# A change to a kernel

A Trainium2 kernel in raw Bass. Each change is traced through the code before it is run; then its result is given, and at the end why.

## The inputs

From the reference program:

~~~python
kernel_name = 'mk_sandwich_d1_jaxref_r8_e66c07'
~~~

The reference program's inputs, by name, type and shape:

~~~text
L0_attn_x: float32 [16, 256, 128]
L0_attn_ln_g: float32 [128]
L0_attn_ln_b: float32 [128]
L0_attn_W_h: float32 [128, 512]
L0_attn_b_h: float32 [512]
L0_attn_W_qk: float32 [128, 128]
L0_attn_b_qk: float32 [128]
L0_attn_os_gamma: float32 [4, 128]
L0_attn_os_beta: float32 [4, 128]
L0_attn_rel_emb: float32 [32, 1]
L0_attn_W_out: float32 [256, 128]
L0_attn_b_out: float32 [128]
L0_ffn_w1_w: float32 [512, 128]
L0_ffn_w1_s: float32 [512]
L0_ffn_w2_w: float32 [512, 128]
L0_ffn_w2_s: float32 [512]
L0_ffn_h1_w: float32 [512, 512]
L0_ffn_h1_s: float32 [512]
L0_ffn_h2_w: float32 [512, 512]
L0_ffn_h2_s: float32 [512]
L0_ffn_w3_w: float32 [128, 512]
L0_ffn_w3_s: float32 [128]
~~~

## The kernel

This version passes the check below. Parts that the changes do not touch are left out, as marked.

~~~python
from contextlib import ExitStack
import numpy as np
import concourse.bass as bass
from concourse import mybir
P = 128
DIM = 128
HID = 256
FFN = 512
TOKENS = 4096
ROW = 256
GROUP = 32
CHUNK = 512
CHUNKS = TOKENS // CHUNK
TILES = CHUNK // P
ROWS = CHUNK // ROW
KF = FFN // P
KH = HID // P
# ... lines 18 to 25 left out
FFN_COLS = W3 + KF * DIM
# ... lines 27 to 29 left out
C_LNG, C_LNB, C_BG, C_BQK, C_GAMMA, C_BETA = 0, 1, 2, 4, 5, 9
C_S1, C_S2, C_SH1, C_SH2, C_S3 = 13, 17, 21, 25, 29
VEC_COLS = 30
QUAD_Q, LIN_Q, QUAD_K, LIN_K = range(4)
WHOLE = (slice(0, CHUNK), range(TILES), 0)
# ... lines 35 to 44 left out
def build(nc, x, att_w, ffn_w, vectors, bias_v, b_out, rel_emb, one_hot, identity, out):
    ctx = ExitStack()
    with ctx:
        def sb(name, shape, dt=F32):
            return ctx.enter_context(nc.sbuf_tensor(name, shape, dt))
        def sem(name):
            return ctx.enter_context(nc.semaphore(name))
# ... lines 52 to 54 left out
        ffn = sb("ffn", [P, FFN_COLS])
# ... lines 56 to 66 left out
        bias_raw = sb("bias_raw", [BR, HID])
        bias_sum = sb("bias_sum", [BR, HID])
        bias_rnd = sb("bias_rnd", [BR, HID], F32R)
        bias_rows = sb("bias_rows", [P, HID], F32R)
# ... lines 71 to 78 left out
        x_in = sb("x_in", [P, TILES, DIM])
        x_in1 = sb("x_in1", [P, TILES, DIM])
        x_res = sb("x_res", [P, TILES, DIM])
        x_norm = sb("x_norm", [P, TILES, DIM])
        x_norm_b = sb("x_norm_b", [P, TILES, DIM])
        x_hat = sb("x_hat", [P, TILES, DIM])
        xt_hi = sb("xt_hi", [P, CHUNK], F32R)
# ... lines 86 to 97 stand in the diff
        x1 = sb("x1", [P, TILES, DIM])
        x1_hat = sb("x1_hat", [P, TILES, DIM])
        x1_res = sb("x1_res", [P, TILES, DIM])
# ... lines 101 to 108 left out
        att_g = gelu_t[:, 0:2, :].rearrange("p m n -> p (m n)")[:, 0:WOUT]
        g1_hi = sb("g1_hi", [P, KF, CHUNK], F32R)
        g1_lo = sb("g1_lo", [P, KF, CHUNK], F32R)
# ... lines 112 to 117 stand in the diff
        bn = {n: sb(f"bn_{n}", [P, TILES, 6]) for n in NORMS}
        mv = {n: sb(f"mv_{n}", [P, TILES, 2]) for n in NORMS}
        arg = {n: sb(f"arg_{n}", [P, 2 * TILES]) for n in NORMS}
        rstd = {n: sb(f"rstd_{n}", [P, 2 * TILES]) for n in NORMS}
        bank = [ctx.enter_context(nc.psum_tensor(f"bank{b}", [P, CHUNK], F32)) for b in range(8)]
        B_LAST, B_V, B_GATE, B_SIM, B_TURN, B_TURN1, B_TOK = 0, (1, 2), (4, 5), 5, 6, 0, 7
        B_SAME, B_OTHER = 6, 3
# ... lines 125 to 127 left out
        vec_in, att_in, x_loaded, res_loaded = sem("vec_in"), sem("att_in"), sem("x_loaded"), sem("res_loaded")
        x1_loaded = sem("x1_loaded")
        rel_in, ident_in, bout_in, bias_in = sem("rel_in"), sem("ident_in"), sem("bout_in"), sem("bias_in")
        ffn_in = [sem(f"ffn_in{p}") for p in range(len(FFN_PIECES))]
        out_w_in = sem("out_w_in")
        out_free = sem("out_free")
        waits_passed = sem("waits_passed")
        consts_set, att_scaled, att_rounded, att_split = (
            sem("consts_set"), sem("att_scaled"), sem("att_rounded"), sem("att_split"))
        lnb_set, bias_ps, bias_added, bias_split = sem("lnb_set"), sem("bias_ps"), sem("bias_added"), sem("bias_split")
        rel_ps, rel_row_set, rel_bias_in, gqk_set = (
            sem("rel_ps"), sem("rel_row_set"), sem("rel_bias_in"), sem("gqk_set"))
        ffn_hi_in = [sem(f"ffn_hi_in{p}") for p in range(len(FFN_PIECES))]
        lo_summed, lo_ps, lo_total_set, exact_flag_set = (
            sem("lo_summed"), sem("lo_ps"), sem("lo_total_set"), sem("exact_flag_set"))
        bn_done = {n: sem(f"bn_done_{n}") for n in bn}
        mv_done = {n: sem(f"mv_done_{n}") for n in bn}
        arg_done = {n: sem(f"arg_done_{n}") for n in bn}
        rstd_done = {n: sem(f"rstd_done_{n}") for n in bn}
        x_normed, x_hat_set, norm_b_set = sem("x_normed"), sem("x_hat_set"), sem("norm_b_set")
        xt_ps, xt_hi_set, xt_lo_set = sem("xt_ps"), sem("xt_hi_set"), sem("xt_lo_set")
        qk_ps, v_ps, gate_ps = sem("qk_ps"), sem("v_ps"), sem("gate_ps")
# ... lines 150 to 155 stand in the diff
            sem("proj_ps"), sem("y_att_set"), sem("y_hat_set"), sem("x1_set"), sem("x1_hat_set"))
        x1_kept, x1t_ps, x1t_hi_set, x1t_lo_set = (
            sem("x1_kept"), sem("x1t_ps"), sem("x1t_hi_set"), sem("x1t_lo_set"))
        w1_ps, w2_ps, silu_set = sem("w1_ps"), sem("w2_ps"), sem("silu_set")
# ... lines 160 to 165 stand in the diff
        out_chunks = out.rearrange("(c t p) d -> c p t d", p=P, t=TILES)
        def col(c, n=1):
            return vec[:, c:c + n]
        def cols(t):
            return slice(t * P, (t + 1) * P)
        def flat(buffer):
            return buffer[:, :, :].rearrange("p t d -> p (t d)")
        def follows_another(i):
            return not (isinstance(i, int) and i == 0)
        def x_norm_of(i):
            if not follows_another(i):
                return "x0", 0, x_res
            return "x", i - 1, x_in1 if isinstance(i, int) and i == 1 else x_in
        def qk_bank(i):
            return B_OTHER if isinstance(i, int) and i == 1 else B_TOK
        def sim_bank(i):
            return (B_TOK, B_SAME0)[i] if isinstance(i, int) and i < 2 else B_SIM
        def same_bank(i):
            return B_SAME if follows_another(i) else B_SAME0
# ... lines 185 to 188 left out
        def _(sp):
            def load_x(i):
                if not isinstance(i, int):
                    sp.wait_ge(x_hat_set, i)
                    sp.wait_ge(x_normed, i)
                sp.dma_start(x_in[:, :, :], x_chunks[i]).then_inc(x_loaded, 16)
            def load_residual(i):
                if follows_another(i):
                    sp.wait_ge(x1_set, i)
                sp.dma_start(x_res[:, :, :], x_chunks[i]).then_inc(res_loaded, 16)
            def store(f):
# ... lines 200 to 205 stand in the diff
            sp.dma_start(ident[:, :], identity).then_inc(ident_in, 16)
            sp.dma_start(x_in1[:, :, :], x_chunks[1]).then_inc(x1_loaded, 16)
            sp.dma_start(att[:, WOUT:ATT_COLS], att_w[:, WOUT:ATT_COLS]).then_inc(out_w_in, 16)
            for p, (a, b) in enumerate(FFN_PIECES):
                sp.dma_start(ffn[:, a:b], ffn_w[:, a:b]).then_inc(ffn_in[p], 16)
            load_x(2)
            with sp.Fori(1, CHUNKS - 2) as i:
# ... lines 213 to 219 left out
            for f, (s, tiles, b) in HALVES:
                sp.wait_ge(out_ready, f + 1)
                sp.dma_start(out_chunks[CHUNKS - 1][:, tiles[0]:tiles[-1] + 1, :],
                             y_out[:, tiles[0]:tiles[-1] + 1, :]).then_inc(out_free, 16)
            sp.wait_ge(out_free, 16 * (CHUNKS + 2))
        @block.tensor
        def _(pe):
            def turn_x_hat(i):
                pe.wait_ge(x_hat_set, i + 1)
                for t in range(TILES):
                    last = pe.transpose(bank[B_TURN][:, cols(t)], x_hat[:, t, :], ident[:, :])
                last.then_inc(xt_ps, 1)
            def project_qk(i, bank_is_free=False):
# ... lines 233 to 235 left out
                ps = bank[qk_bank(i)][:, :]
# ... lines 237 to 242 left out
                pe.matmul(ps, att_hi[:, w], xt_lo[:, :], start=False, stop=True).then_inc(qk_ps, 1)
            def project_v(i, tiles=range(TILES)):
                w = slice(WV, WV + HID)
                for t in tiles:
                    ps = bank[B_V[t // 2]][:, (t % 2) * HID:(t % 2 + 1) * HID]
# ... lines 248 to 250 left out
                    last = pe.matmul(ps, ones_r[:, :], bias_rows[:, :], start=False, stop=True)
                    if t % 2:
                        last.then_inc(v_ps, 1)
            def project_gate(i, blocks=range(KH)):
                for k in blocks:
                    if k == KH - 1 and sim_bank(i) == B_GATE[k]:
                        pe.wait_ge(sim_biased, i + 1)
                    ps = bank[B_GATE[k]][:, :]
                    w = slice(WG + k * P, WG + (k + 1) * P)
                    pe.matmul(ps, att_hi[:, w], xt_hi[:, :], start=True, stop=False)
                    pe.matmul(ps, att_hi[:, w], xt_lo[:, :], start=False, stop=False)
                    pe.matmul(ps, att_lo[:, w], xt_hi[:, :], start=False, stop=True).then_inc(gate_ps, 1)
            def similarities(i):
                pe.wait_ge(quad_heads, i + 1)
                for t in range(TILES):
                    last = pe.matmul(bank[sim_bank(i)][:, cols(t)], head_t[:, QUAD_K, cols(t)],
                                     head_t[:, QUAD_Q, cols(t)], start=True, stop=True)
                last.then_inc(sim_ps, 1)
            def linear_scores(i):
                pe.wait_ge(lin_heads, i + 1)
                for t in range(TILES):
                    last = pe.matmul(bank[B_OTHER][:, cols(t)], head_t[:, LIN_K, cols(t)],
                                     head_t[:, LIN_Q, cols(t ^ 1)], start=True, stop=True)
                last.then_inc(other_ps, 1)
                for t in range(TILES):
                    last = pe.matmul(bank[same_bank(i)][:, cols(t)], head_t[:, LIN_K, cols(t)],
# ... lines 277 to 297 stand in the diff
                                         att[:, WOUT + k * DIM:WOUT + (k + 1) * DIM],
                                         start=(k == 0), stop=(k == KH - 1))
                last.then_inc(proj_ps, 1)
            def turn_x1_hat(i):
                pe.wait_ge(x1_hat_set, i + 1)
                for t in range(TILES):
                    last = pe.transpose(bank[turn1_bank(i)][:, cols(t)], x1_hat[:, t, :], ident[:, :])
                last.then_inc(x1t_ps, 1)
            def weigh(ps, at, hi, lo, start, stop, with_lo):
                w = slice(at, at + P)
                if with_lo:
                    pe.matmul(ps, ffn[:, w], hi.bitcast(F32), start=start, stop=False)
                    return pe.matmul(ps, ffn[:, w], lo.bitcast(F32), start=False, stop=stop)
                pe.matmul(ps, ffn_hi[:, w], hi, start=start, stop=False)
                return pe.matmul(ps, ffn_hi[:, w], lo, start=False, stop=stop)
            def gated_layer(f, with_lo, part=WHOLE, blocks=range(KF)):
                s, tiles, b0 = part
                for m in blocks:
                    for at, b, done in ((W1, 2 * m % 4, w1_ps), (W2, 2 * m % 4 + 1, w2_ps)):
                        if m >= 2 and at == W1:
                            pe.wait_ge(silu_set, KF * f + m - 1)
                        if m >= 2 and at == W2:
                            pe.wait_ge(h0_set, KF * f + m - 1)
                        weigh(bank[b0 + b][:, s], at + m * P, x1t_hi[:, s], x1t_lo[:, s], True, True,
                              with_lo).then_inc(done, 1)
# ... lines 323 to 345 left out
            def first_hidden_layer(f, with_lo, part=WHOLE, blocks=range(KF)):
                if 0 in blocks:
                    pe.wait_ge(silu_set, KF * f + KF)
                    pe.wait_ge(h0_set, KF * f + KF - 1)
                hidden_layer(f, H1, h0_hi, h0_lo, h0_hi_set, h0_lo_set, h1_ps, blocks, with_lo, part)
            def second_hidden_layer(f, with_lo, part=WHOLE, blocks=range(KF)):
                hidden_layer(f, H2, g1_hi, g1_lo, g1_hi_set, g1_lo_set, h2_ps, blocks, with_lo, part)
# ... lines 353 to 405 left out
            pe.wait_ge(v_set, 3)
# ... lines 407 to 409 left out
            mix(1)
            keep_busy(WAIT_NORM, B_V[1])
# ... lines 412 to 432 stand in the diff
                    if ahead:
                        project_qk(i + 1)
                    last_layer(f, range(KF - 1), with_lo)
                    if ahead:
                        project_v(i + 1, range(TILES // 2))
                        last_layer(f, [KF - 1], with_lo)
# ... lines 439 to 449 stand in the diff
                (fa, a), (fb, b) = HALVES
                pe.wait_ge(x1t_hi_set, CHUNKS)
                pe.wait_ge(x1t_lo_set, CHUNKS)
                pe.wait_ge(y_att_set, CHUNKS)
                gated_layer(fa, with_lo, a, range(KF // 2))
                last_layer(CHUNKS - 2, [KF - 1], with_lo)
                gated_layer(fa, with_lo, a, range(KF // 2, KF))
                turn_z(CHUNKS - 2, range(TILES), B_LAST_Z)
                gated_layer(fb, with_lo, b, range(1))
                pe.wait_ge(z_copied, 1)
                gated_layer(fb, with_lo, b, range(1, 2))
                first_hidden_layer(fa, with_lo, a, range(KF // 2))
                gated_layer(fb, with_lo, b, range(2, KF))
                first_hidden_layer(fa, with_lo, a, range(KF // 2, KF))
                first_hidden_layer(fb, with_lo, b)
                second_hidden_layer(fa, with_lo, a)
                second_hidden_layer(fb, with_lo, b)
                last_layer(fa, range(KF), with_lo, a)
                last_layer(fb, range(KF), with_lo, b)
# ... lines 469 to 479 left out
        def _(act):
            def activations_qk(i):
                act.wait_ge(qk_ps, i + 1)
                act.activation(qk_t[:, :], bank[qk_bank(i)][:, :], ACT.Silu,
                               bias=bias_gqk[:, KH:KH + 1]).then_inc(qk_set, 1)
            def linear_heads(i):
                act.wait_ge(qk_set, i + 1)
                for h in (LIN_Q, LIN_K):
                    last = act.activation(head_t[:, h, :], qk_t[:, :], ACT.Identity,
                                          bias=col(C_BETA + h), scale=col(C_GAMMA + h))
                last.then_inc(lin_heads, 1)
# ... lines 491 to 496 stand in the diff
                for k in blocks:
                    act.wait_ge(gate_ps, KH * i + k + 1)
                    act.activation(gate_t[:, k, :], bank[B_GATE[k]][:, :], ACT.Silu,
                                   bias=bias_gqk[:, k:k + 1]).then_inc(gate_set, 1)
            def round_x_hat(i):
                act.wait_ge(xt_ps, i + 1)
# ... lines 503 to 510 stand in the diff
                act.activation(scratch[:, a:b], low_halves[:, a:b], ACT.Copy,
                               accum_out=lo_sums[:, p:p + 1]).then_inc(lo_summed, 1)
            def round_x1_hat(i):
                act.wait_ge(x1t_ps, i + 1)
                act.copy(x1t_hi[:, :], bank[turn1_bank(i)][:, :]).then_inc(x1t_hi_set, 1)
            def silu_w1(f, part=WHOLE, blocks=range(KF)):
                s, tiles, b0 = part
                for m in blocks:
                    act.wait_ge(w1_ps, KF * f + m + 1)
                    act.activation(silu_t[:, m, s], bank[b0 + 2 * m % 4][:, s], ACT.Silu,
                                   scale=col(C_S1 + m)).then_inc(silu_set, 1)
            def gelus(f, ps_done, scale, hi, hi_set, part=WHOLE, blocks=range(KF)):
                s, tiles, b0 = part
                for m in blocks:
                    act.wait_ge(ps_done, KF * f + m + 1)
                    act.activation(gelu_t[:, m, s], bank[b0 + m][:, s], ACT.Gelu,
                                   scale=col(scale + m))
                    act.activation(hi[:, m, s], bank[b0 + m][:, s], ACT.Gelu,
                                   scale=col(scale + m)).then_inc(hi_set, 1)
            def scale_z(f, part=WHOLE):
                s, tiles, b0 = part
                act.wait_ge(w3_ps, f + 1)
                act.mul(z_t[:, s], bank[b0 + B_LAST][:, s], col(C_S3)).then_inc(z_set, 1)
# ... lines 534 to 536 left out
            act.activation(unused[:, :], ones[:, :], ACT.Silu)
# ... lines 538 to 541 left out
            for n in range(2):
                last = act.mul(rel_row[:, n * CHUNK:(n + 1) * CHUNK], bank[B_REL[n]][0:1, :], float(DIM) ** 0.5)
            last.then_inc(rel_row_set, 1)
            act.wait_ge(att_scaled, 1)
            act.copy(att_hi[:, :], att_g).then_inc(att_rounded, 1)
            round_x_hat(0)
            act.wait_ge(gqk_set, 1)
            activations_qk(0)
            linear_heads(0)
# ... lines 551 to 556 stand in the diff
            sum_ffn_low(2)
            act.wait_ge(quad_heads, 1)
            activations_qk(1)
            linear_heads(1)
            activations_gate(1, [0])
            sum_ffn_low(3)
            activations_v(1)
            sum_ffn_low(4)
# ... lines 565 to 577 stand in the diff
                gelus(i - 1, h2_ps, C_SH2, g2_hi, g2_hi_set, blocks=[KF - 1])
                if ahead:
# ... lines 580 to 589 stand in the diff
            (fa, a), (fb, b) = HALVES
            silu_w1(fa, a, range(KF // 2))
            scale_z(CHUNKS - 2)
            silu_w1(fa, a, range(KF // 2, KF))
            act.wait_ge(z_tok_ps, CHUNKS - 1)
            act.copy(flat(z_tok), bank[B_LAST_Z][:, :]).then_inc(z_copied, 1)
            silu_w1(fb, b)
            for f, part in HALVES:
                gelus(f, h1_ps, C_SH1, g1_hi, g1_hi_set, part)
            for f, part in HALVES:
                gelus(f, h2_ps, C_SH2, g2_hi, g2_hi_set, part)
# ... lines 601 to 603 left out
        def _(dve):
            def statistics(name, i, tile_of, tiles=range(TILES)):
# ... lines 606 to 609 left out
                dve.sem_inc(waits_passed, 1)
                for t in tiles:
                    last = dve.bn_aggr(mv[name][:, t, :], bn[name][:, t, :])
                last.then_inc(mv_done[name], 1)
            def normalize(name, to, tile_of, done, root=0, tiles=range(TILES)):
# ... lines 615 to 632 left out
            def x_normalize_twice(i):
                name, n, source = x_norm_of(i)
                dve.wait_ge(rstd_done[name], n + 1)
                normalize(name, x_hat, of(source), x_hat_set, root=TILES)
            def x_normalize(i):
                name, n, source = x_norm_of(i)
                if follows_another(i):
                    dve.wait_ge(norm_b_set, i)
                else:
                    dve.wait_ge(rstd_done[name], 2)
                normalize(name, x_norm, of(source), x_normed)
            def low_x_hat(i):
                dve.wait_ge(xt_hi_set, i + 1)
                dve.tensor_tensor(xt_lo[:, :], bank[B_TURN][:, :], xt_hi[:, :].bitcast(F32),
                                  ALU.subtract).then_inc(xt_lo_set, 1)
            def quadratic_heads(i):
                dve.wait_ge(qk_set, i + 1)
                for h in (QUAD_K, QUAD_Q):
                    last = dve.tensor_scalar(head_t[:, h, :], qk_t[:, :], col(C_GAMMA + h),
                                             col(C_BETA + h), ALU.mult, ALU.add)
                last.then_inc(quad_heads, 1)
            def bias_similarities(i):
                dve.wait_ge(sim_ps, i + 1)
                dve.scalar_tensor_tensor(sim_b[:, :, :], bank[sim_bank(i)][:, :].rearrange("p (t q) -> p t q", q=P),
                                         1.0 / GROUP, rel_bias[:, :].unsqueeze(1).broadcast_to([P, TILES, P]),
                                         ALU.mult, ALU.add).then_inc(sim_biased, 1)
            def square_relu(i):
                dve.wait_ge(sim_biased, i + 1)
                dve.scalar_tensor_tensor(flat(attn), flat(sim_b), 0.0, flat(sim_b),
                                         ALU.max, ALU.mult).then_inc(attn_set, 1)
            def weigh_same_tile(i):
                dve.wait_ge(same_ps, i + 1)
# ... lines 665 to 673 stand in the diff
                    dve.tensor_tensor(gated_t[:, k, :], bank[B_GATE[k]][:, :], gate_t[:, k, :],
                                      ALU.mult).then_inc(gated_set, 1)
            def add_x_norm(i):
                dve.wait_ge(proj_ps, i + 1)
                dve.wait_ge(norm_b_set, i + 1)
                dve.tensor_tensor(flat(y_att), bank[B_TOK][:, :], flat(x_norm_b),
# ... lines 680 to 682 left out
            def y_normalize(i):
                dve.wait_ge(rstd_done["att"], i + 1)
                normalize("att", y_hat, of(y_att), y_hat_set)
            def add_x(i):
                dve.wait_ge(y_hat_set, i + 1)
                dve.wait_ge(res_loaded, 16 * i + 16)
                if follows_another(i):
# ... lines 690 to 694 left out
            def x1_normalize(i):
                dve.wait_ge(rstd_done["x1"], i + 1)
                normalize("x1", x1_hat, of(x1), x1_hat_set)
            def low_x1_hat(i):
                dve.wait_ge(x1t_hi_set, i + 1)
                dve.tensor_tensor(x1t_lo[:, :], bank[turn1_bank(i)][:, :], x1t_hi[:, :].bitcast(F32),
                                  ALU.subtract).then_inc(x1t_lo_set, 1)
            def gated_product(f, m, part=WHOLE):
                s, tiles, b0 = part
                dve.wait_ge(silu_set, KF * f + m + 1)
                dve.wait_ge(w2_ps, KF * f + m + 1)
                dve.scalar_tensor_tensor(h0[:, m, s], bank[b0 + 2 * m % 4 + 1][:, s], col(C_S2 + m),
                                         silu_t[:, m, s], ALU.mult, ALU.mult).then_inc(h0_set, 1)
            def low_h0(f, m, part=WHOLE):
                s, tiles, b0 = part
                dve.wait_ge(h0_hi_set, KF * f + m + 1)
                dve.tensor_tensor(h0_lo[:, m, s], h0[:, m, s], h0_hi[:, m, s].bitcast(F32),
                                  ALU.subtract).then_inc(h0_lo_set, 1)
            def gated_layer(f, part=WHOLE, first_is_made=False):
                if not first_is_made:
                    gated_product(f, 0, part)
                for m in range(1, KF):
                    gated_product(f, m, part)
                    low_h0(f, m - 1, part)
                low_h0(f, KF - 1, part)
            def low_gelu(f, m, hi, lo, hi_set, lo_set, part=WHOLE):
                s, tiles, b0 = part
                dve.wait_ge(hi_set, KF * f + m + 1)
                dve.tensor_tensor(lo[:, m, s], gelu_t[:, m, s], hi[:, m, s].bitcast(F32),
                                  ALU.subtract).then_inc(lo_set, 1)
            def z_statistics(f, b=B_TOK, tiles=range(TILES)):
                dve.wait_ge(z_tok_ps, f + 1)
                statistics("ffn", f, of_bank(b), tiles)
            def z_normalize(f, b=B_TOK, tiles=range(TILES)):
                dve.wait_ge(rstd_done["ffn"], f + 1)
                normalize("ffn", z_hat, of_bank(b), z_hat_set, tiles=tiles)
# ... lines 731 to 745 left out
            dve.tensor_scalar(att_g, att[:, 0:WOUT], col(C_LNG), None, ALU.mult).then_inc(att_scaled, 1)
            x_normalize_twice(0)
            dve.wait_ge(att_rounded, 1)
            dve.tensor_tensor(att_lo[:, :], att_g, att_hi[:, :].bitcast(F32),
                              ALU.subtract).then_inc(att_split, 1)
# ... lines 751 to 753 left out
            dve.tensor_tensor(bias_gqk[:, :], bank[B_BIAS][:, HID:HID + KH + 1], col(C_BG, KH + 1),
                              ALU.add).then_inc(gqk_set, 1)
            dve.tensor_tensor(bias_sum[:, :], bank[B_BIAS][0:BR, 0:HID], bias_raw[:, :],
# ... lines 757 to 762 left out
            dve.tensor_tensor(bias_rows[GROUP:BR, :], bias_sum[GROUP:BR, :],
                              bias_rnd[GROUP:BR, :].bitcast(F32), ALU.subtract).then_inc(bias_split, 1)
            x_statistics(1)
            dve.wait_ge(rel_bias_in, 16 * (P // GROUP))
# ... lines 767 to 772 stand in the diff
            low_x_hat(1)
            add_x_norm(0)
            quadratic_heads(1)
            y_normalize(0)
            bias_similarities(1)
            add_x(0)
# ... lines 779 to 784 stand in the diff
            dve.tensor_scalar(exact_flag[:, :], lo_total[:, :], 0.0, None, ALU.is_le).then_inc(exact_flag_set, 1)
            x1_normalize(0)
            x_normalize(1)
            low_x1_hat(0)
            def low_gelu1(f, m):
                low_gelu(f, m, g1_hi, g1_lo, g1_hi_set, g1_lo_set)
            def low_gelu2(f, m):
# ... lines 792 to 822 stand in the diff
                low_gelu2(f, 3)
                if ahead:
# ... lines 825 to 834 stand in the diff
            (fa, a), (fb, b) = HALVES
            gated_layer(fa, a)
            gated_product(fb, 0, b)
            dve.wait_ge(z_copied, 1)
            statistics("ffn", CHUNKS - 2, of(z_tok))
            gated_layer(fb, b, first_is_made=True)
            dve.wait_ge(rstd_done["ffn"], CHUNKS - 1)
            normalize("ffn", z_hat, of(z_tok), z_hat_set)
            for f, part in HALVES:
                for m in range(KF):
                    low_gelu(f, m, g1_hi, g1_lo, g1_hi_set, g1_lo_set, part)
            for f, part in HALVES:
                for m in range(KF):
                    low_gelu(f, m, g2_hi, g2_lo, g2_hi_set, g2_lo_set, part)
            for f, (s, tiles, b0) in HALVES:
# ... lines 850 to 856 stand in the diff
                dve.tensor_tensor(y_out[:, a:b, :], z_hat[:, a:b, :], x1_res[:, a:b, :],
                                  ALU.add).then_inc(out_ready, 1)
        @block.gpsimd
        def _(pool):
            def after(semaphore, value):
                pool.wait_ge(semaphore, value)
                pool.sem_inc(waits_passed, 1)
            def root(name, i, tiles=range(TILES), once=True, twice=False):
                after(mv_done[name], 1 if name == "x0" else i + 1)
                a, b = tiles[0], tiles[-1] + 1
                if once:
                    last = pool.tensor_scalar(arg[name][:, a:b], mv[name][:, a:b, 1], 1.0, EPS,
                                              ALU.mult, ALU.add)
                if twice:
                    last = pool.tensor_scalar(arg[name][:, TILES:2 * TILES], mv[name][:, :, 1], 1.0 + EPS,
                                              EPS * EPS, ALU.mult, ALU.add)
                    a, b = (a if once else TILES), 2 * TILES
                last.then_inc(arg_done[name], 1)
# ... lines 875 to 880 stand in the diff
                    root(name, n, twice=True)
                else:
                    root(name, 0, once=False, twice=True)
            def add_b_out(i):
                pool.wait_ge(x_normed, i + 1)
                if follows_another(i):
                    pool.wait_ge(y_att_set, i)
                pool.tensor_tensor(x_norm_b[:, :, :], x_norm[:, :, :],
                                   bout[:, :].unsqueeze(1).broadcast_to([P, TILES, DIM]),
                                   ALU.add).then_inc(norm_b_set, 1)
            def linear_heads(i):
                after(qk_set, i + 1)
                for h in (LIN_Q, LIN_K):
                    last = pool.tensor_scalar(head_t[:, h, :], qk_t[:, :], col(C_GAMMA + h),
                                              col(C_BETA + h), ALU.mult, ALU.add)
                last.then_inc(lin_heads, 1)
            def round_h0(f, part=WHOLE):
                s, tiles, b0 = part
                for m in range(KF):
# ... lines 900 to 912 stand in the diff
            root_x(0)
            pool.wait_ge(rel_row_set, 1)
# ... lines 915 to 918 left out
            pool.wait_ge(att_split, 1)
            root("x0", 1)
# ... lines 921 to 929 stand in the diff
            keep_x1(0)
            add_b_out(1)
# ... lines 932 to 946 stand in the diff
            (fa, a), (fb, b) = HALVES
            round_h0(fa, a)
            round_h0(fb, b)
            root("ffn", CHUNKS - 2)
            make_out(CHUNKS - 2)
            keep_x1(CHUNKS - 1)
            for f, (s, tiles, b0) in HALVES:
                root("ffn", f, tiles=tiles)
# ... lines 955 to 1002 left out
~~~

## The check

Each version is built for the chip and then run in the instruction-level simulator with its race detector on. The run must end, and the outputs must be finite and agree with the reference within bounds. A version can fail by a data race, a semaphore race, a deadlock, NaN or inf, wrong values, a read of memory that it has not written, or a refusal by the build. The simulator fills memory that was never written with NaN and refuses most reads of bytes that still belong to an earlier tile.

## Change 1, to the kernel above

~~~diff
--- before.py
+++ after.py
@@ -86,12 +86,15 @@
         xt_lo = sb("xt_lo", [P, CHUNK], F32R)
         qk_t = sb("qk_t", [P, CHUNK])
         v_tok = sb("v_tok", [P, TILES, HID])
+        v_hi = sb("v_hi", [P, TILES, HID], F32R)
+        v_lo = sb("v_lo", [P, TILES, HID], F32R)
         gate_t = sb("gate_t", [P, KH, CHUNK])
         head_t = sb("head_t", [P, 4, CHUNK])
         sim_b = sb("sim_b", [P, TILES, P])
         attn = sb("attn", [P, TILES, P])
-        weights = sb("weights", [P, ROWS, 4, P])
-        same_tile, other_tile = weights[:, :, 0:4:3, :], weights[:, :, 1:3, :]
+        same_w = sb("same_w", [P, ROWS, 2, P])
+        w_hi = sb("w_hi", [P, ROWS, 4, P], F32R)
+        w_lo = sb("w_lo", [P, ROWS, 4, P], F32R)
         gated_t = sb("gated_t", [P, KH, CHUNK])
         y_att = sb("y_att", [P, TILES, DIM])
         y_hat = sb("y_hat", [P, TILES, DIM])
@@ -112,6 +115,8 @@
         g2_hi, g2_lo = h0_hi, h0_lo
         z_t = sb("z_t", [P, CHUNK])
         z_hat = sb("z_hat", [P, TILES, DIM])
+        mean_root = sb("mean_root", [P, TILES])
+        minus_mean = sb("minus_mean", [P, TILES])
         z_tok = x_norm
         y_out = sb("y_out", [P, TILES, DIM])
         NORMS = ("x0", "x", "att", "x1", "ffn")
@@ -150,6 +155,8 @@
         qk_set, v_set, gate_set = sem("qk_set"), sem("v_set"), sem("gate_set")
         quad_heads, lin_heads = sem("quad_heads"), sem("lin_heads")
         same_ps, same_set, other_ps, other_set = sem("same_ps"), sem("same_set"), sem("other_ps"), sem("other_set")
+        v_lo_set, same_hi_set, same_lo_set, other_lo_set = (
+            sem("v_lo_set"), sem("same_hi_set"), sem("same_lo_set"), sem("other_lo_set"))
         sim_ps, sim_biased, attn_set = sem("sim_ps"), sem("sim_biased"), sem("attn_set")
         mix_ps, gated_set = sem("mix_ps"), sem("gated_set")
         proj_ps, y_att_set, y_hat_set, x1_set, x1_hat_set = (
@@ -160,6 +167,7 @@
         h0_set, h0_hi_set, h0_lo_set = sem("h0_set"), sem("h0_hi_set"), sem("h0_lo_set")
         h1_ps, g1_hi_set, g1_lo_set = sem("h1_ps"), sem("g1_hi_set"), sem("g1_lo_set")
         h2_ps, g2_hi_set, g2_lo_set = sem("h2_ps"), sem("g2_hi_set"), sem("g2_lo_set")
+        mean_root_set, minus_mean_set = sem("mean_root_set"), sem("minus_mean_set")
         w3_ps, z_set, z_tok_ps, z_copied, z_hat_set, out_ready = (
             sem("w3_ps"), sem("z_set"), sem("z_tok_ps"), sem("z_copied"), sem("z_hat_set"), sem("out_ready"))
         x_chunks = x.rearrange("(c t p) d -> c p t d", p=P, t=TILES)
@@ -200,6 +208,7 @@
                 sp.wait_ge(out_ready, f + 1)
                 sp.dma_start(out_chunks[f], y_out[:, :, :]).then_inc(out_free, 16)
             sp.sem_inc(out_free, 16)
+            sp.sem_inc(z_hat_set, 1)
             load_residual(0)
             sp.dma_start(vec[:, :], vectors).then_inc(vec_in, 16)
             sp.dma_start(att[:, 0:WOUT], att_w[:, 0:WOUT]).then_inc(att_in, 16)
@@ -277,21 +286,26 @@
                                      head_t[:, LIN_Q, cols(t)], start=True, stop=True)
                 last.then_inc(same_ps, 1)
             def mix(i, blocks=range(KH)):
-                pe.wait_ge(other_set, i + 1)
+                pe.wait_ge(other_lo_set, i + 1)
                 for k in blocks:
                     pe.wait_ge(gate_set, KH * i + k + 1)
                     for r in range(ROWS):
-                        pe.wait_ge(same_set, ROWS * i + r + 1)
+                        pe.wait_ge(same_lo_set, ROWS * i + r + 1)
                         if k == 0:
-                            pe.wait_ge(v_set, 2 * i + r + 1)
+                            pe.wait_ge(v_lo_set, 2 * i + r + 1)
                         for t in range(2):
-                            last = pe.matmul(bank[B_GATE[k]][:, r * ROW:(r + 1) * ROW],
-                                             v_tok[:, 2 * r + t, k * P:(k + 1) * P],
-                                             weights[:, r, 2 * t:2 * t + 2, :].rearrange("p a q -> p (a q)"),
-                                             start=(t == 0), stop=(t == 1))
+                            ps = bank[B_GATE[k]][:, r * ROW:(r + 1) * ROW]
+                            hi, lo = (v[:, 2 * r + t, k * P:(k + 1) * P] for v in (v_hi, v_lo))
+                            by_hi, by_lo = (w[:, r, 2 * t:2 * t + 2, :].rearrange("p a q -> p (a q)")
+                                            for w in (w_hi, w_lo))
+                            pe.matmul(ps, hi, by_hi, start=(t == 0), stop=False)
+                            pe.matmul(ps, hi, by_lo, start=False, stop=False)
+                            last = pe.matmul(ps, lo, by_hi, start=False, stop=(t == 1))
                     last.then_inc(mix_ps, 1)
             def project_out(i):
                 pe.wait_ge(gated_set, KH * i + KH)
+                if follows_another(i):
+                    pe.wait_ge(z_hat_set, i)
                 for t in range(TILES):
                     for k in range(KH):
                         last = pe.matmul(bank[B_TOK][:, cols(t)], gated_t[:, k, cols(t)],
@@ -412,21 +426,24 @@
             turn_x1_hat(0)
             keep_busy(WAIT_SPLIT, B_V[1])
             def steps(with_lo):
+                def gated_whole(f):
+                    pe.wait_ge(x1t_hi_set, f + 1)
+                    pe.wait_ge(x1t_lo_set, f + 1)
+                    pe.wait_ge(other_set, f + 2)
+                    gated_layer(f, with_lo)
                 def ffn_and_attention(i, ahead):
                     f = i - 1
-                    pe.wait_ge(x1t_hi_set, f + 1)
-                    pe.wait_ge(x1t_lo_set, f + 1)
-                    gated_layer(f, with_lo)
+                    first_hidden_layer(f, with_lo, WHOLE, range(2))
                     project_out(i)
-                    first_hidden_layer(f, with_lo, WHOLE, range(2))
+                    first_hidden_layer(f, with_lo, WHOLE, range(2, KF))
                     if ahead:
                         turn_x_hat(i + 1)
-                    first_hidden_layer(f, with_lo, WHOLE, range(2, KF))
+                    second_hidden_layer(f, with_lo, WHOLE, range(2))
                     if ahead:
                         pe.wait_ge(xt_hi_set, i + 2)
                         pe.wait_ge(xt_lo_set, i + 2)
                         project_gate(i + 1, [0])
-                    second_hidden_layer(f, with_lo, WHOLE, range(KF - 1))
+                    second_hidden_layer(f, with_lo, WHOLE, [2])
                     if not ahead:
                         turn_x1_hat(i)
                     second_hidden_layer(f, with_lo, WHOLE, [KF - 1])
@@ -439,11 +456,13 @@
                         project_v(i + 1, range(TILES // 2, TILES))
                         pe.wait_ge(qk_set, i + 2)
                         turn_z(f, range(TILES), B_TOK)
+                        turn_x1_hat(i)
                         similarities(i + 1)
                         linear_scores(i + 1)
                         project_gate(i + 1, [1])
-                        turn_x1_hat(i)
+                        gated_whole(i)
                         mix(i + 1)
+                gated_whole(0)
                 with pe.Fori(1, CHUNKS - 1) as i:
                     ffn_and_attention(i, True)
                 ffn_and_attention(CHUNKS - 1, False)
@@ -491,6 +510,8 @@
             def activations_v(i, halves=range(2)):
                 for n in halves:
                     act.wait_ge(v_ps, 2 * i + n + 1)
+                    act.activation(v_hi[:, 2 * n:2 * n + 2, :].rearrange("p t d -> p (t d)"),
+                                   bank[B_V[n]][:, :], ACT.Silu)
                     act.activation(v_tok[:, 2 * n:2 * n + 2, :].rearrange("p t d -> p (t d)"),
                                    bank[B_V[n]][:, :], ACT.Silu).then_inc(v_set, 1)
             def activations_gate(i, blocks=range(KH)):
@@ -503,8 +524,12 @@
                 act.copy(xt_hi[:, :], bank[B_TURN][:, :]).then_inc(xt_hi_set, 1)
             def weigh_other_tile(i):
                 act.wait_ge(other_ps, i + 1)
-                act.mul(other_tile, bank[B_OTHER][:, :].rearrange("p (r t q) -> p r t q", r=ROWS, t=2),
+                act.mul(w_hi[:, :, 1:3, :], bank[B_OTHER][:, :].rearrange("p (r t q) -> p r t q", r=ROWS, t=2),
                         1.0 / ROW).then_inc(other_set, 1)
+            def round_same_tile(i):
+                for r in range(ROWS):
+                    act.wait_ge(same_set, ROWS * i + r + 1)
+                    act.copy(w_hi[:, r, 0:4:3, :], same_w[:, r, :, :]).then_inc(same_hi_set, 1)
             def sum_ffn_low(p):
                 a, b = FFN_PIECES[p]
                 act.wait_ge(ffn_in[p], 16)
@@ -551,6 +576,7 @@
             activations_gate(0)
             weigh_other_tile(0)
             activations_v(0)
+            round_same_tile(0)
             sum_ffn_low(0)
             sum_ffn_low(1)
             round_x_hat(1)
@@ -565,13 +591,18 @@
             weigh_other_tile(1)
             sum_ffn_low(5)
             activations_gate(1, [1])
+            round_same_tile(1)
             round_x1_hat(0)
+            def z_normalize(f):
+                act.wait_ge(minus_mean_set, f + 1)
+                for t in range(TILES):
+                    last = act.activation(z_hat[:, t, :], bank[B_TOK][:, cols(t)], ACT.Identity,
+                                          bias=minus_mean[:, t:t + 1], scale=rstd["ffn"][:, t:t + 1])
+                last.then_inc(z_hat_set, 1)
             def step(i, ahead):
-                silu_w1(i - 1)
-                gelus(i - 1, h1_ps, C_SH1, g1_hi, g1_hi_set, blocks=range(2))
+                gelus(i - 1, h1_ps, C_SH1, g1_hi, g1_hi_set)
                 if ahead:
                     round_x_hat(i + 1)
-                gelus(i - 1, h1_ps, C_SH1, g1_hi, g1_hi_set, blocks=range(2, KF))
                 gelus(i - 1, h2_ps, C_SH2, g2_hi, g2_hi_set, blocks=range(KF - 1))
                 if not ahead:
                     round_x1_hat(i)
@@ -580,10 +611,15 @@
                     activations_qk(i + 1)
                     scale_z(i - 1)
                     activations_v(i + 1)
+                    round_x1_hat(i)
                     activations_gate(i + 1, [0])
                     weigh_other_tile(i + 1)
                     activations_gate(i + 1, [1])
-                    round_x1_hat(i)
+                    silu_w1(i, blocks=[0])
+                    round_same_tile(i + 1)
+                    silu_w1(i, blocks=range(1, KF))
+                    z_normalize(i - 1)
+            silu_w1(0)
             with act.Fori(1, CHUNKS - 1) as i:
                 step(i, True)
             step(CHUNKS - 1, False)
@@ -665,9 +701,19 @@
                 dve.wait_ge(attn_set, i + 1)
                 for r in range(ROWS):
                     dve.scalar_tensor_tensor(
-                        same_tile[:, r, :, :],
+                        same_w[:, r, :, :],
                         bank[same_bank(i)][:, r * ROW:(r + 1) * ROW].rearrange("p (t q) -> p t q", q=P),
                         1.0 / ROW, attn[:, 2 * r:2 * r + 2, :], ALU.mult, ALU.add).then_inc(same_set, 1)
+            def low_other_tile(i):
+                dve.wait_ge(other_set, i + 1)
+                dve.scalar_tensor_tensor(
+                    w_lo[:, :, 1:3, :], bank[B_OTHER][:, :].rearrange("p (r t q) -> p r t q", r=ROWS, t=2),
+                    1.0 / ROW, w_hi[:, :, 1:3, :].bitcast(F32), ALU.mult, ALU.subtract).then_inc(other_lo_set, 1)
+            def low_same_tile(i):
+                for r in range(ROWS):
+                    dve.wait_ge(same_hi_set, ROWS * i + r + 1)
+                    dve.tensor_tensor(w_lo[:, r, 0:4:3, :], same_w[:, r, :, :],
+                                      w_hi[:, r, 0:4:3, :].bitcast(F32), ALU.subtract).then_inc(same_lo_set, 1)
             def gate_mix(i):
                 for k in range(KH):
                     dve.wait_ge(mix_ps, KH * i + k + 1)
@@ -767,6 +813,8 @@
             bias_similarities(0)
             square_relu(0)
             weigh_same_tile(0)
+            low_other_tile(0)
+            low_same_tile(0)
             x_normalize_twice(1)
             x_normalize(0)
             gate_mix(0)
@@ -779,6 +827,8 @@
             square_relu(1)
             x1_statistics(0)
             weigh_same_tile(1)
+            low_other_tile(1)
+            low_same_tile(1)
             dve.wait_ge(lo_ps, 1)
             dve.reduce_sum(lo_total[:, :], bank[B_SPARE][0:1, 0:len(FFN_PIECES)], AX_X).then_inc(lo_total_set, 1)
             dve.wait_ge(lo_total_set, 1)
@@ -792,31 +842,24 @@
                 low_gelu(f, m, g2_hi, g2_lo, g2_hi_set, g2_lo_set)
             def step(i, ahead):
                 f = i - 1
+                gate_mix(i)
                 if ahead:
                     x_statistics(i + 1)
-                gate_mix(i)
-                gated_layer(f)
+                low_gelu1(f, 0)
                 if ahead:
                     x_normalize_twice(i + 1)
+                low_gelu1(f, 1)
                 add_x_norm(i)
-                low_gelu1(f, 0)
-                low_gelu1(f, 1)
+                low_gelu1(f, 2)
+                low_gelu1(f, 3)
+                y_normalize(i)
                 if ahead:
                     low_x_hat(i + 1)
-                y_normalize(i)
-                low_gelu1(f, 2)
                 add_x(i)
-                low_gelu1(f, 3)
                 x1_statistics(i)
-                if ahead:
-                    x_normalize(i + 1)
-                    low_gelu2(f, 0)
-                    low_gelu2(f, 1)
-                    x1_normalize(i)
-                else:
-                    x1_normalize(i)
-                    low_gelu2(f, 0)
-                    low_gelu2(f, 1)
+                low_gelu2(f, 0)
+                low_gelu2(f, 1)
+                x1_normalize(i)
                 low_gelu2(f, 2)
                 if not ahead:
                     low_x1_hat(i)
@@ -825,10 +868,19 @@
                     quadratic_heads(i + 1)
                     z_statistics(f)
                     bias_similarities(i + 1)
+                    low_x1_hat(i)
                     square_relu(i + 1)
                     weigh_same_tile(i + 1)
-                    z_normalize(f)
-                    low_x1_hat(i)
+                    low_other_tile(i + 1)
+                    gated_product(i, 0)
+                    low_same_tile(i + 1)
+                    gated_product(i, 1)
+                    low_h0(i, 0)
+                    for m in range(2, KF):
+                        gated_product(i, m)
+                        low_h0(i, m - 1)
+                    low_h0(i, KF - 1)
+            gated_layer(0)
             with dve.Fori(1, CHUNKS - 1) as i:
                 step(i, True)
             step(CHUNKS - 1, False)
@@ -850,7 +902,7 @@
                 z_statistics(f, b0 + B_Z, tiles)
             for f, (s, tiles, b0) in HALVES:
                 z_normalize(f, b0 + B_Z, tiles)
-                dve.wait_ge(z_hat_set, f + 1)
+                dve.wait_ge(z_hat_set, f + 2)
                 dve.wait_ge(out_free, 16 * CHUNKS)
                 dve.wait_ge(x1_kept, CHUNKS)
                 a, b = tiles[0], tiles[-1] + 1
@@ -875,6 +927,22 @@
                 pool.wait_ge(arg_done[name], i + 1)
                 pool.tensor_tensor(rstd[name][:, a:b], arg[name][:, a:b], minus_half[:, a:b],
                                    ALU.pow).then_inc(rstd_done[name], 1)
+            def root_z(f):
+                root("ffn", f)
+                pool.wait_ge(rstd_done["ffn"], f + 1)
+                pool.tensor_tensor(mean_root[:, :], mv["ffn"][:, :, 0], rstd["ffn"][:, 0:TILES],
+                                   ALU.mult).then_inc(mean_root_set, 1)
+                pool.wait_ge(mean_root_set, f + 1)
+                pool.tensor_scalar(minus_mean[:, :], mean_root[:, :], -1.0, None,
+                                   ALU.mult).then_inc(minus_mean_set, 1)
+            def x_normalize(i):
+                pool.wait_ge(rstd_done["x"], i)
+                if follows_another(i):
+                    pool.wait_ge(norm_b_set, i)
+                for t in range(TILES):
+                    last = pool.tensor_scalar(x_norm[:, t, :], x_in[:, t, :], mv["x"][:, t, 0:1],
+                                              rstd["x"][:, t:t + 1], ALU.subtract, ALU.mult)
+                last.then_inc(x_normed, 1)
             def root_x(i):
                 name, n, source = x_norm_of(i)
                 if follows_another(i):
@@ -900,13 +968,19 @@
                     after(h0_set, KF * f + m + 1)
                     pool.tensor_scalar(h0_hi[:, m, s], h0[:, m, s], 1.0, 0.0,
                                        ALU.mult, ALU.add).then_inc(h0_hi_set, 1)
+            def low_values(i):
+                for n in range(2):
+                    after(v_set, 2 * i + n + 1)
+                    pool.tensor_tensor(v_lo[:, 2 * n:2 * n + 2, :], v_tok[:, 2 * n:2 * n + 2, :],
+                                       v_hi[:, 2 * n:2 * n + 2, :].bitcast(F32),
+                                       ALU.subtract).then_inc(v_lo_set, 1)
             def keep_x1(f):
                 if follows_another(f):
                     pool.wait_ge(out_ready, f)
                 after(x1_set, f + 1)
                 pool.tensor_scalar(flat(x1_res), flat(x1), 1.0, 0.0, ALU.mult, ALU.add).then_inc(x1_kept, 1)
             def make_out(f):
-                pool.wait_ge(z_hat_set, f + 1)
+                pool.wait_ge(z_hat_set, f + 2)
                 pool.wait_ge(out_free, 16 * f + 16)
                 pool.tensor_tensor(flat(y_out), flat(z_hat), flat(x1_res), ALU.add).then_inc(out_ready, 1)
             pool.wait_ge(consts_set, 1)
@@ -921,9 +995,11 @@
             root_x(1)
             for p, (a, b) in enumerate(FFN_PIECES):
                 pool.dma_start(ffn_hi[:, a:b], ffn_w[:, a:b]).then_inc(ffn_hi_in[p], 16)
+            low_values(0)
             pool.wait_ge(bout_in, 16)
             add_b_out(0)
             root("att", 0)
+            low_values(1)
             root("x1", 0)
             pool.wait_ge(vec_in, 16)
             pool.wait_ge(x1_hat_set, 1)
@@ -932,15 +1008,19 @@
             def step(i, ahead):
                 if ahead:
                     root_x(i + 1)
-                round_h0(i - 1)
                 root("att", i)
+                if ahead:
+                    x_normalize(i + 1)
+                    add_b_out(i + 1)
                 root("x1", i)
                 if ahead:
-                    add_b_out(i + 1)
                     linear_heads(i + 1)
-                    root("ffn", i - 1)
+                    low_values(i + 1)
+                    root_z(i - 1)
+                    round_h0(i)
                     make_out(i - 1)
                     keep_x1(i)
+            round_h0(0)
             with pool.Fori(1, CHUNKS - 1) as i:
                 step(i, True)
             step(CHUNKS - 1, False)
~~~

### Trace

1. The hunks in order.
   - Buffers: adds `v_hi`, `v_lo`, `same_w`, `w_hi`, `w_lo`, `mean_root`, `minus_mean`; drops `weights`.
   - Semaphores: adds `v_lo_set`, `same_hi_set`, `same_lo_set`, `other_lo_set`, `mean_root_set`, `minus_mean_set`.
   - SP: one `sem_inc(z_hat_set, 1)`.
   - PE `mix`: three split products, waiting on the `_lo_set` semaphores. `project_out` gains a `z_hat_set` wait.
   - PE loop: `gated_whole(f)` moves to the end of the previous step, ahead of `mix(i + 1)`; it uses banks 0 to 3. `turn_x1_hat(i)` moves ahead of `similarities`.
   - ACT: extra `v_hi` Silu, `w_hi` from `B_OTHER`, `round_same_tile`, `z_normalize` from `B_TOK`, and `silu_w1(i)` moved to the end of the step.
   - DVE: `low_other_tile` (reads bank 3), `low_same_tile`, gated products for chunk i at the step's end, and `z_hat_set` wait constant +1.
   - Pool: `root_z`, `x_normalize`, `low_values`, and `round_h0(i)` moved.

2. `z_hat_set` counts. SP gives 1, and ACT `z_normalize(i - 1)` for i=1..6 gives 2..7. The tail `normalize("ffn", z_hat, of(z_tok), z_hat_set)` gives 8, and the two halves follow.
   - `project_out(1)` waits for 1, `project_out(2)` for 2, `project_out(7)` for 7.
   - `make_out(0)` waits for 2 and `make_out(6)` for 8.
   - Can ACT's first increment stand in for SP's at `project_out(1)`? It needs `turn_z(0)`, which PE issues after `project_out(1)`, so no.
   - The counts agree.

3. `B_TOK` (bank 7). In step i, `turn_z(f, range(TILES), B_TOK)` writes it, then DVE `z_statistics(f)` and ACT `z_normalize(f)` read it. The next PE writer is `project_out(i + 1)`, after `pe.wait_ge(z_hat_set, i + 1)`. The value i+1 is exactly 1 plus the i ACT normalizations through f=i-1. ACT itself waits on `minus_mean_set`, which follows the root of those statistics, so both readers are covered.

4. `x_normed` now comes from DVE for chunks 0 and 1, then from Pool. Pool's first increment (chunk 2) follows `add_b_out(1)`, whose `pool.wait_ge(x_normed, i + 1)` asks for 2. That requires both DVE increments. `pool.wait_ge(rstd_done["x"], i)` for chunk 2 asks for 2, which is n+1 with n=1. The overwrite of `x_norm` waits for `norm_b_set` >= i, set by its last reader.

5. Split values. `v_hi` is written just before `v_tok` on ACT, and `v_set` sits on the later instruction. ACT is a strict FIFO and Pool waits for `v_set`, so `low_values` sees both. `mix` waits for `v_lo_set` 2i+r+1. Rewriting `v_hi` for chunk i+1 follows `v_ps`, issued by PE after `mix(i)`. All operands are SBUF, so Pool's rule against PSUM holds. The matmul operands are all F32R.

6. Split weights. `w_hi[:, :, 1:3, :]` is written by ACT and `w_hi[:, r, 0:4:3, :]` by ACT from `same_w`. `w_lo` takes indices 1 and 2 from `low_other_tile`, and 0 and 3 from `low_same_tile`. All four slots are written before `mix` reads them, through `other_lo_set` and `same_lo_set`. Each DVE instruction here has at most one PSUM tensor input.

7. Does the moved order lock up? Step 1, end part:
   - PE runs `turn_z`, `turn_x1_hat(1)`, `similarities(2)`, `linear_scores(2)`, `project_gate(2,[1])`, `gated_whole(1)`, `mix(2)`.
   - The m=2 products wait for silu 0 and h0 0. ACT issues `silu_w1(i, blocks=[0])` before `round_same_tile(2)`.
   - DVE issues `gated_product(i, 0)` before `low_same_tile(2)`.
   - m=3 waits for silu 1, after `round_same_tile(2)`, which needs `same_set` from the earlier `weigh_same_tile(2)`.
   - Pool's `round_h0(1)` precedes `make_out(0)`, and ACT's `z_normalize(0)` needs only `minus_mean_set` from `root_z(0)`, issued earlier.
   - No cycle shows.

8. Bank 3 in the same stretch. `B_SAME, B_OTHER = 6, 3`. PE `linear_scores(i + 1)` writes `bank[B_OTHER]`. Two engines now read it: ACT `weigh_other_tile(i + 1)`, incrementing `other_set`, and DVE `low_other_tile(i + 1)`, incrementing `other_lo_set`. The next PE writer was formerly far off, after `mix(i + 1)`. Which is it now? In `gated_layer(i)` with WHOLE, b0=0, the m=1 pair uses banks `2 * m % 4` = 2 and `2 * m % 4 + 1` = 3. The W2 product of m=1 therefore writes bank 3 whole.

9. What holds that write until DVE has read? `gated_whole(i)` waits for `x1t_hi_set` i+1, `x1t_lo_set` i+1 and `other_set` i+2.
   - `other_set` covers the ACT read only.
   - `x1t_lo_set` i+1 comes from DVE `low_x1_hat(i)`. In the step this stands before `square_relu(i + 1)`, `weigh_same_tile(i + 1)` and `low_other_tile(i + 1)`, so its increment says nothing of the later read.
   - The waits on `silu_set` and `h0_set` apply only from `m >= 2`.
   - The `sim_biased` wait in `project_gate(i + 1, [1])` concerns `bias_similarities`, also earlier on DVE.
   - `pe.wait_ge(other_lo_set, i + 1)` stands in `mix(i + 1)`, after the whole gated layer.

10. Does the first call hide it? For `gated_whole(0)`, prologue DVE order is `low_other_tile(1)`, `low_same_tile(1)`, then `low_x1_hat(0)`. There `x1t_lo_set` >= 1 does follow the read of bank 3, so the first trip is ordered. In loop trip i=1 the order is reversed: `low_x1_hat(1)`, `square_relu(2)`, two `weigh_same_tile(2)` instructions, `low_other_tile(2)`. PE needs only three weighings (W1 m0, W2 m0, W1 m1) after its waits before it writes bank 3. That write can land before or during the DVE read. The PSUM page of the Trainium skill says a TensorE write together with a VectorE read on one bank and quadrant is a collision. Trips 2..6 repeat this.

11. Remaining places.
   - Banks 1 and 2 (`B_V`): ACT reads them in `activations_v(i + 1)` before `weigh_other_tile(i + 1)`, so `other_set` i+2 covers them.
   - Bank 0, if it is `turn1_bank(i)`, is covered by `x1t_lo_set`; the function body is left out.
   - `h0_hi` shares memory with `g2_hi`. `round_h0(i)` follows `root_z(i - 1)`, which follows `turn_z` and so the last layer's reads.
   - `z_hat`: ACT overwrites it after `minus_mean_set` f+1, which Pool issues behind `make_out(f - 1)`.
   - The SBUF total cannot be formed from the printed lines.

12. Weighing. The counts and split buffers hold, and no deadlock was found. The DVE read of bank 3 in `low_other_tile(i + 1)` and the PE write of W2, m=1, in `gated_layer(i)` have no ordering chain from the first loop trip on. This does not depend on timing for a detector that tracks order. The forecast is a data race on the PSUM bank `B_OTHER`, met before any wrong values would be compared.

Verdict before the run: it fails with a data race (chance of passing: 4 in 100).

### Result

The version failed with a data race.

~~~text
PsumBankConflict: PSUM bank conflict (core 0): DVE READ(bank3) and the earlier PE WRITE(bank3) both use PSUM bank 3, partitions 0-31, and nothing orders them: the earlier instruction is PE instruction #319 and engine DVE is only synchronized with PE instructions through #308.
Prior Instruction I-564 :  PE Matmult out=[dt.float32@bank3_set:[[512, 128], [1, 512]]] in=[dt.float32r@x1t_lo_set:[[512, 128], [1, 512]], dt.float32r@ffn_hi_set+640:[[5632, 128], [1, 128]]] start_tensor_calc=False stop_tensor_calc=True tile_size=(128, 128) tile_position=(0, 0)  update:S[w2_ps]++1
Current Instruction I-2236 : DVE TensorScalarPtr wait:S[other_set]>=R[DVE_tmp_2175] out=[dt.float32r@w_lo_set+128:[[1024, 128], [512, 2], [1, 256]]] in=[dt.float32@bank3_set:[[512, 128], [1, 512]], 0.00390625, dt.float32@w_hi_set+128:[[1024, 128], [512, 2], [1, 256]]] op0=AluOpType.mult reverse0=False op1=AluOpType.subtract reverse1=False apply_transpose=False is_tensor_scalar_addr=False is_scalar_tensor_tensor=True is_tensor_tensor_scan=False negate_second_output=False  update:S[other_lo_set]++1
~~~

## Trying a fix

Steps 8 to 10 found this. PE instruction #319, I-564, updates `w2_ps` and writes bank3, the W2 product with m=1. I-2236 is the read in `low_other_tile`. DVE has seen PE only through #308, and the `other_set` wait of `gated_whole` covers only ACT's read.

~~~diff
--- before.py
+++ after.py
@@ -430,5 +430,5 @@
                     pe.wait_ge(x1t_hi_set, f + 1)
                     pe.wait_ge(x1t_lo_set, f + 1)
-                    pe.wait_ge(other_set, f + 2)
+                    pe.wait_ge(other_lo_set, f + 2)
                     gated_layer(f, with_lo)
                 def ffn_and_attention(i, ahead):
~~~

`other_lo_set` at f + 2 comes after DVE's read of bank 3, and DVE waits for `other_set` first, so ACT's reads of banks 1, 2 and 3 stay covered. All that `low_other_tile(i + 1)` needs is issued by PE before `gated_whole(i)`, and the prologue already runs it before `low_x1_hat(0)`, so no new deadlock shows. The counts match `mix(i + 1)`. What remains is a second fault that the first hid, perhaps in left-out lines. Chance of passing: 86 in 100.

The patched version passed the check.

The pass confirms that this order removes the conflict and that the moved order neither locks up nor fails otherwise in the simulator; the patched version was not run on a chip. The patch cures the fault: the wait now follows both readers of bank 3. It gives up the overlap of the m=0 products and the W1 product of m=1 with DVE's read; keeping the `other_set` wait in `gated_whole` and waiting for `other_lo_set` just before the m=1 W2 product would keep it. That variant was not run.

## Why change 1 failed

The deciding rule, in the message and on the Trainium skill's PSUM page, is that two engines need ordering per bank and quadrant. Before the change only ACT read the scores that `linear_scores` leaves in `B_OTHER`, and `mix(i + 1)`, with its wait on `other_set`, stood before the next gated layer.

A chip can be harmed too: an overlap raises `PSUM_COLLISION`, and a write landing first replaces the scores DVE needs. Not run on a chip.

The trace in hindsight. Steps 8 to 10 decided it, and they hold. The register-held wait on `other_set` in the message agrees with a loop trip. The semaphore counts of step 2 recount correctly: `z_hat_set` goes 1, then 2 to 7, then 8.

Step 11 on bank 0 rested on the body of `turn1_bank`, which is left out, and the SBUF total could not be formed. The patched version was built and passed, so its buffers fit. No second fault showed.

To carry over. When a change adds another engine's read of a PSUM bank, or moves the next matmul into that bank earlier, check that the matmul is ordered after the completion of every reader of the quadrants it writes, by its own wait or through a chain of waits. Check this in a loop trip too, because the prologue's instruction order may differ.
